# A change to a kernel

A Trainium2 kernel in raw Bass. Each change is traced through the code before it is run; then its result is given, and at the end why.

## The inputs

From the reference program:

~~~python
kernel_name = 'mk_audio_tower_d1_tok_audfeat1024_r4_d3783b'
~~~

The reference program's inputs, by name, type and shape:

~~~text
x: float32 [64, 250, 256]
L0_tok_W: float32 [256, 288]
L0_tok_b: float32 [256]
L0_attn_w_qkv: float32 [256, 768]
L0_attn_b_qkv: float32 [768]
L0_attn_w_out: float32 [256, 256]
L0_attn_b_out: float32 [256]
L0_ffn_ternary_weight: int32 [256, 256]
L0_ffn_bias: float32 [256]
L0_ffn_act_scale: float32 []
~~~

## The kernel

This version passes the check below. Parts that the changes do not touch are left out, as marked.

~~~python
from contextlib import ExitStack
import concourse.bass as bass
from concourse import mybir
ALU = mybir.AluOpType
ACT = mybir.ActivationFunctionType
AX = mybir.AxisListType
F32 = mybir.dt.float32
BF16 = mybir.dt.bfloat16
I32 = mybir.dt.int32
P = 128
POOL = 4
POS = 32
HEADS = 16
TOPK_SHARE = 0.1
EPS = 1e-5
ACT_MAX = 127.0
ROUND = 12582912.0
F32_MAX = 3.4028234e38
SETUP_BIASES = 10
C_ID, C_INV, C_EVEN, C_ODD, C_FF = 0, P, P + 1, P + 2, P + 3
C_ALL = C_FF + P
def audio_tower(nc, x, w_tok, b_tok, w_qkv, b_qkv, w_out, b_out, w_ffn, b_ffn, act_scale, consts, out):
    B, M, D = x.shape
    N = out.shape[1]
    T = B // 2
    HD = D // HEADS
    PAIRS = HEADS // 2
    TOP = int(TOPK_SHARE * N)
    CH = D // P
    SCALE = float(HD) ** -0.5
    FULL = N - 1 if M < POOL * N else N
    TAIL = M - POOL * FULL
    ROWS = 4
    U = 4
    LAST_LAG = 4
    FIRST_LOOPED = LAST_LAG + 2
    assert D == 2 * P and N == 63 and 2 * HD == 32 and 0 < TOP < 8 and TAIL > 0 and T % 4 == 0
    with ExitStack() as ctx:
        def sb(name, shape, dt=F32):
            return ctx.enter_context(nc.sbuf_tensor(name, shape, dt))
        def sem(name):
            return ctx.enter_context(nc.semaphore(name))
        cst = sb("cst", [P, C_ALL])
        w_tok_rows = sb("w_tok_rows", [P, CH, D + POS])
        w_tokT = sb("w_tokT", [P, CH, D])
        w_posT = sb("w_posT", [POS, D])
        wqkv = sb("wqkv", [P, CH, 3 * D])
        wo = sb("wo", [P, CH, D])
        tern_i = sb("tern_i", [P, CH, D], I32)
        tern_f = sb("tern_f", [P, CH, D])
        ternT = sb("ternT", [P, CH, D], BF16)
        rows = sb("rows", [1, 3 * D + 1])
        bqk = sb("bqk", [P, 2, CH])
        bv = sb("bv", [P, CH])
        bv_wide = sb("bv_wide", [P, CH, P])
        bk_par = sb("bk_par", [P, CH, 2])
        ones = sb("ones", [P, P])
        pos_bias = sb("pos_bias", [P, D])
        attn_bias = sb("attn_bias", [P, D])
        ffn_bias = sb("ffn_bias", [P, D])
        scl = sb("scl", [P, 8])
        ident = cst[:, C_ID:C_ID + P]
        X = sb("X", [P, 2, POOL * D])
# ... lines 64 to 76 left out
        top8 = sb("top8", [P, 2, HEADS, 8])
# ... lines 78 to 83 left out
        pr = sb("pr", [P, 2, HEADS, 64])
# ... lines 85 to 97 left out
        expo = sb("expo", [P, 1])
        psS = ctx.enter_context(nc.psum_tensor("psS", [P, ROWS, 512], F32))
        psQK = ctx.enter_context(nc.psum_tensor("psQK", [P, 4, P], F32))
        psB = ctx.enter_context(nc.psum_tensor("psB", [P, 3, 512], F32))
        ps_s = psS[:, :, 0:256]
        psT = psS[:, 0:2, :].rearrange("p b (j n) -> p (b j) n", n=P)
        ps_ff = psS[:, 2, 0:256]
        ps_v, ps_oT = psB[:, 0, 0:256], psB[:, 0, 256:512]
        ps_x, ps_n = psB[:, 1, 0:256], psB[:, 1, 256:512]
        ps_h, ps_ao = psB[:, 2, 0:256], psB[:, 2, 256:512]
        consts_in = sem("consts_in")
        tok_w_in = sem("tok_w_in")
        qkv_w_in = sem("qkv_w_in")
        out_w_in = sem("out_w_in")
        ffn_w_in = sem("ffn_w_in")
        rows_in = sem("rows_in")
        bias_in = sem("bias_in")
        cleared = sem("cleared")
        ones_set = sem("ones_set")
        zeroed = sem("zeroed")
        setup_ps = sem("setup_ps")
        setup_sb = sem("setup_sb")
        setup_dve = sem("setup_dve")
        x_in = [sem(f"x_in{i}") for i in range(2)]
# ... lines 122 to 124 left out
        xsT_done = sem("xsT_done")
        h_ps = sem("h_ps")
        h_done = sem("h_done")
# ... lines 128 to 134 left out
        hnT_done = sem("hnT_done")
# ... lines 136 to 138 left out
        v_done = sem("v_done")
        s_ps = sem("s_ps")
        s_done = sem("s_done")
        top8_done = sem("top8_done")
# ... lines 143 to 152 left out
        pT_done = sem("pT_done")
# ... lines 154 to 156 left out
        h2_done = sem("h2_done")
# ... lines 158 to 166 left out
        xiT_done = sem("xiT_done")
        ff_ps = sem("ff_ps")
        y_done = sem("y_done")
# ... lines 170 to 173 left out
        class Tile:
            def __init__(self, u, c):
                self.u, self.c = u, c
            def plus(self, d):
                return Tile(self.u, self.c + d)
            def exists(self):
                return not isinstance(self.u, int) or 0 <= U * self.u + self.c < T
            def has(self, back):
                return (self.c if not isinstance(self.u, int) else U * self.u + self.c) >= back
            def index(self):
                return self.u * U + self.c
            def count(self, back=0, per=1, less=0):
                return self.u * (U * per) + ((self.c - back + 1) * per - less)
            def uses(self, back, per):
                return self.u * (U // 2 * per) + ((self.c - back) // 2 + 1) * per
        def run_steps(eng, stages):
            ahead = max(d for d, _ in stages)
            trips = (T - ahead - FIRST_LOOPED) // U
            def step(n):
                for d, stage in stages:
                    if n.plus(d).exists():
                        stage(n.plus(d))
            for n in range(-ahead, FIRST_LOOPED):
                step(Tile(0, n))
            with eng.Fori(0, trips) as u:
                for n in range(U):
                    step(Tile(u, FIRST_LOOPED + n))
            for n in range(FIRST_LOOPED + trips * U, T + LAST_LAG):
                step(Tile(0, n))
        block = ctx.enter_context(nc.Block())
        @block.sync
        def _(sp):
            def load(t):
                slot = t.c % 2
                if t.has(2):
                    sp.wait_ge(xs_done, t.count(2))
                else:
                    sp.wait_ge(cleared, 1)
                for b in range(2):
                    sp.dma_start(X[64 * b:64 * b + FULL, slot, :], x_full[t.index(), b])\
                        .then_inc(x_in[slot], 16)
                sp.dma_start(X[FULL:P:64, slot, 0:TAIL * D], x_tail[t.index()]).then_inc(x_in[slot], 16)
            def store(t):
                slot = t.c % 2
                sp.wait_ge(y_done, t.count())
                for b in range(2):
                    sp.dma_start(out_t[t.index(), b], y[64 * b:64 * b + N, slot, :])\
                        .then_inc(y_out[slot], 16)
            run_steps(sp, [(5, load), (-4, store)])
            for slot in range(2):
                sp.wait_ge(y_out[slot], 2 * 16 * (T // 2))
        @block.gpsimd
        def _(pool):
            nc.gpsimd.memset(X[:, :, :], 0.0).then_inc(cleared, 1)
            nc.gpsimd.memset(expo[:, :], -0.5).then_inc(zeroed, 1)
            nc.gpsimd.memset(v[:, :, :, :, :, :], 0.0).then_inc(zeroed, 1)
            nc.gpsimd.memset(pr[:, :, :, :], 0.0).then_inc(zeroed, 1)
            pool.wait_ge(zeroed, 3)
            def pool_frames(t):
                slot = t.c % 2
                pool.wait_ge(x_in[slot], t.uses(0, 48))
                nc.gpsimd.tensor_tensor(X[:, slot, 0:2 * D], X[:, slot, 0:2 * D], X[:, slot, 2 * D:4 * D],
                                        ALU.add).then_inc(half_done, 1)
                if t.has(2):
                    pool.wait_ge(xsT_ps, t.count(2))
                pool.wait_ge(half_done, t.count())
                nc.gpsimd.tensor_tensor(xs[:, slot, :], X[:, slot, 0:D], X[:, slot, D:2 * D],
                                        ALU.add).then_inc(xs_done, 1)
            def rstd_1(t):
                slot = t.c % 2
                pool.wait_ge(ve1_done, t.count())
                if t.has(2):
                    pool.wait_ge(hn_done, t.count(2))
                nc.gpsimd.tensor_tensor(rstd1[:, slot:slot + 1], var_eps[:, slot, 0:1], expo[:, :],
                                        ALU.pow).then_inc(rstd1_done, 1)
            def residual_1(t):
                pool.wait_ge(h_done, t.count())
                if t.has(4):
                    pool.wait_ge(h2_done, t.count(4))
                nc.gpsimd.tensor_tensor(hb[:, t.c % 4, :], h[:, t.c % 2, :], attn_bias[:, :],
                                        ALU.add).then_inc(hb_done, 1)
            def subtract_shift(t):
                slot = t.c % 2
                pool.wait_ge(shift_done, t.count())
                pool.wait_ge(s_done, t.count())
                if t.has(2):
# ... lines 260 to 272 left out
            def rstd_2(t):
                slot = t.c % 2
                pool.wait_ge(ve2_done, t.count())
                if t.has(2):
                    pool.wait_ge(rq_done, t.count(2))
                nc.gpsimd.tensor_tensor(rstd2[:, slot:slot + 1], var_eps[:, slot, 1:2], expo[:, :],
                                        ALU.pow).then_inc(rstd2_done, 1)
            def residual_2(t):
                slot = t.c % 2
                pool.wait_ge(h2_done, t.count())
                if t.has(2):
                    pool.wait_ge(y_done, t.count(2))
                nc.gpsimd.tensor_tensor(h2b[:, slot, :], h2[:, slot, :], ffn_bias[:, :],
                                        ALU.add).then_inc(h2b_done, 1)
            run_steps(pool, [(-1, subtract_shift), (-4, residual_2), (1, rstd_1), (-1, keep_top),
                             (3, pool_frames), (-3, rstd_2), (1, residual_1)])
        @block.scalar
        def _(act):
            act.wait_ge(cleared, 1)
            act.dma_start(cst[:, :], consts).then_inc(consts_in, 16)
            act.dma_start(w_tok_rows[:, :, :], w_tok.rearrange("(c p) i -> p c i", p=P)).then_inc(tok_w_in, 16)
            act.dma_start(rows[0:1, 0:D], b_tok).then_inc(rows_in, 16)
            act.dma_start(rows[0:1, D:2 * D], b_out).then_inc(rows_in, 16)
            act.dma_start(rows[0:1, 2 * D:3 * D], b_ffn).then_inc(rows_in, 16)
            act.dma_start(rows[0:1, 3 * D:3 * D + 1], act_scale).then_inc(rows_in, 16)
            act.dma_start(wqkv[:, :, :], w_qkv.rearrange("(c p) o -> p c o", p=P)).then_inc(qkv_w_in, 16)
            b_cols = b_qkv.rearrange("(j c p) -> j p c", c=CH, p=P)
            for j in range(2):
                act.dma_start(bqk[:, j, :], b_cols[j], allow_slow_non_contiguous=True).then_inc(bias_in, 16)
            act.dma_start(bv[:, :], b_cols[2], allow_slow_non_contiguous=True).then_inc(bias_in, 16)
            act.dma_start(wo[:, :, :], w_out.rearrange("(c p) o -> p c o", p=P)).then_inc(out_w_in, 16)
            act.dma_start(tern_i[:, :, :], w_ffn.rearrange("(c p) i -> p c i", p=P)).then_inc(ffn_w_in, 16)
            nc.scalar.preload_act_table_set("natural_log_exp_and_others")
            act.wait_ge(bias_in, 48)
            act.wait_ge(consts_in, 16)
            for c in range(CH):
                for par in range(2):
                    nc.scalar.activation(bk_par[:, c, par:par + 1], bqk[:, 1, c:c + 1], ACT.Copy,
                                         scale=cst[:, C_EVEN + par:C_EVEN + par + 1]).then_inc(setup_sb, 1)
            act.wait_ge(setup_sb, 2 * CH)
            def copy_xsT(t):
                slot = t.c % 2
                act.wait_ge(xsT_ps, t.count())
                if t.has(2):
                    act.wait_ge(h_ps, t.count(2))
                nc.scalar.activation(xsT[:, slot, :, :], ps_x.rearrange("p (c n) -> p c n", c=CH),
                                     ACT.Copy).then_inc(xsT_done, 1)
            def copy_hnT(t):
                slot = t.c % 2
# ... lines 322 to 326 left out
            def bias_qk(t):
# ... lines 328 to 331 left out
                for c in range(CH):
                    nc.scalar.activation(q[:, slot, c, :], psQK[:, c, :], ACT.Identity,
                                         bias=bqk[:, 0, c:c + 1])
# ... lines 335 to 339 left out
                    last.then_inc(qk_done, 1)
            def copy_v(t):
                slot = t.c % 4
                act.wait_ge(v_ps, t.count())
# ... lines 344 to 382 left out
            def copy_oT(t):
# ... lines 384 to 387 left out
                nc.scalar.activation(oT[:, slot, :, :], ps_oT.rearrange("p (c n) -> p c n", c=CH),
                                     ACT.Copy).then_inc(oT_done, 1)
            act.wait_ge(zeroed, 3)
            run_steps(act, [(0, bias_qk), (0, copy_v), (-1, exp_all), (-3, copy_oT), (0, copy_s),
                            (1, copy_hnT), (2, copy_xsT), (-2, copy_pT), (0, exp_top), (0, log_den)])
        @block.vector
        def _(dve):
            nc.vector.memset(ones[:, :], 1.0).then_inc(ones_set, 1)
            dve.wait_ge(ones_set, 1)
            dve.wait_ge(ffn_w_in, 16)
            nc.vector.tensor_scalar(tern_f[:, :, :], tern_i[:, :, :], -1.0, None, ALU.add).then_inc(setup_dve, 1)
            dve.wait_ge(bias_in, 48)
            for c in range(CH):
                nc.vector.tensor_scalar(bv_wide[:, c, :], ones[:, :], bv[:, c:c + 1], None,
                                        ALU.mult).then_inc(setup_dve, 1)
            dve.wait_ge(setup_ps, 1)
            nc.vector.tensor_copy(w_tokT[:, :, :], psQK[:, :, :].rearrange("p (c a) n -> p c (a n)", c=CH))\
                .then_inc(setup_dve, 1)
            nc.vector.tensor_copy(w_posT[:, :], ps_oT[0:POS, :]).then_inc(setup_dve, 1)
            dve.wait_ge(setup_ps, 2)
            nc.vector.tensor_copy(pos_bias[:, :], ps_ao).then_inc(setup_dve, 1)
            dve.wait_ge(setup_ps, 3)
            nc.vector.tensor_copy(attn_bias[:, :], ps_n).then_inc(setup_dve, 1)
            nc.vector.tensor_copy(ffn_bias[:, :], ps_v).then_inc(setup_dve, 1)
            nc.vector.tensor_copy(scl[:, 0:1], psT[:, 0, 0:1]).then_inc(setup_dve, 1)
            nc.vector.tensor_copy(ternT[:, :, :], psT[:, 4:8, :].rearrange("p (c a) n -> p c (a n)", c=CH))\
                .then_inc(setup_dve, 1)
            dve.wait_ge(setup_dve, SETUP_BIASES)
            nc.vector.tensor_scalar(scl[:, 1:2], scl[:, 0:1], EPS, F32_MAX, ALU.max, ALU.min).then_inc(setup_dve, 1)
            nc.vector.tensor_tensor(scl[:, 2:3], scl[:, 0:1], scl[:, 0:1], ALU.is_equal).then_inc(setup_dve, 1)
            dve.wait_ge(setup_dve, SETUP_BIASES + 2)
            nc.vector.reciprocal(scl[:, 3:4], scl[:, 1:2]).then_inc(setup_dve, 1)
            nc.vector.tensor_tensor(scl[:, 4:5], scl[:, 1:2], scl[:, 2:3], ALU.mult).then_inc(setup_dve, 1)
            dve.wait_ge(setup_dve, SETUP_BIASES + 4)
            inv_scale, scale_back = scl[:, 3:4], scl[:, 4:5]
            def sum_top(t):
                slot = t.c % 2
                dve.wait_ge(etop_done, t.count())
                if t.has(2):
                    dve.wait_ge(lden_done, t.count(2))
                nc.vector.tensor_reduce(den[:, slot, :], etop[:, slot, :, :], AX.X, ALU.add)\
                    .then_inc(den_done, 1)
            def make_shift(t):
# ... lines 431 to 434 left out
                nc.vector.scalar_tensor_tensor(
                    out=shift[:, slot, :], in0=lden[:, slot, :], scalar=1.0 / SCALE,
                    in1=top8[:, slot, :, 0], op0=ALU.mult, op1=ALU.add).then_inc(shift_done, 1)
            def mask_top(t):
                slot = t.c % 2
                dve.wait_ge(s_done, t.count())
                dve.wait_ge(top8_done, t.count())
                if t.has(2):
# ... lines 443 to 519 left out
            def integers(t):
# ... lines 521 to 524 left out
                nc.vector.tensor_scalar(xiT[:, slot, :, :], ps_x.rearrange("p (c n) -> p c n", c=CH),
                                        ROUND - ACT_MAX, ROUND, ALU.max, ALU.subtract).then_inc(xiT_done, 1)
            def top_scores(t):
                slot = t.c % 2
                dve.wait_ge(s_done, t.count())
                if t.has(2):
                    dve.wait_ge(shift_done, t.count(2))
                    dve.wait_ge(mask_done, t.count(2))
                dve.nop(nofuse=True)
                for g in range(HEADS):
                    last = nc.vector.max(out=top8[:, slot, g, :], in_=s[:, slot, g, 0:N])
                last.then_inc(top8_done, 1)
            def shift_top(t):
                slot = t.c % 2
                dve.wait_ge(top8_done, t.count())
# ... lines 540 to 545 left out
            def finished(t):
# ... lines 547 to 551 left out
                nc.vector.scalar_tensor_tensor(
                    out=y[:, slot, :], in0=ps_ff, scalar=scale_back, in1=h2b[:, slot, :],
                    op0=ALU.mult, op1=ALU.add).then_inc(y_done, 1)
            run_steps(dve, [(-4, quant_scale), (-1, mask_top), (1, tokens), (-4, scaled), (1, statistics_1),
                            (-4, rounded), (1, moments_1), (1, variance_1), (-4, integers), (1, normalise),
                            (0, top_scores), (0, shift_top), (-3, attended), (0, sum_top),
                            (-3, statistics_2), (0, make_shift), (-3, moments_2), (-4, finished),
                            (-3, variance_2)])
        @block.tensor
        def _(pe):
            pe.wait_ge(consts_in, 16)
            pe.wait_ge(tok_w_in, 16)
            for c in range(CH):
                for o in range(CH):
                    nc.tensor.transpose(psQK[:, 2 * c + o, :], w_tok_rows[:, o, c * P:(c + 1) * P], ident)
            for o in range(CH):
                last = nc.tensor.transpose(ps_oT[0:POS, o * P:(o + 1) * P], w_tok_rows[:, o, D:D + POS], ident)
            last.then_inc(setup_ps, 1)
            pe.wait_ge(ones_set, 1)
            pe.wait_ge(rows_in, 64)
            pe.wait_ge(setup_dve, 5)
            nc.tensor.matmul(ps_ao, cst[0:POS, C_FF:C_FF + P], w_posT[:, :], start=True, stop=False)
            nc.tensor.matmul(ps_ao, ones[0:1, :], rows[0:1, 0:D], start=False, stop=True).then_inc(setup_ps, 1)
            pe.wait_ge(out_w_in, 16)
            for c in range(CH):
                nc.tensor.matmul(ps_n, bv_wide[:, c, :], wo[:, c, :], start=(c == 0), stop=False)
            nc.tensor.matmul(ps_n, ones[0:1, :], rows[0:1, D:2 * D], start=False, stop=True)
            nc.tensor.matmul(ps_v, ones[0:1, :], rows[0:1, 2 * D:3 * D], start=True, stop=True)
            nc.tensor.matmul(psT[:, 0, 0:1], ones[0:1, :], rows[0:1, 3 * D:3 * D + 1], start=True, stop=True)
            for c in range(CH):
                for o in range(CH):
                    last = nc.tensor.transpose(psT[:, 4 + 2 * c + o, :], tern_f[:, o, c * P:(c + 1) * P], ident)
            last.then_inc(setup_ps, 1)
            pe.wait_ge(qkv_w_in, 16)
            pe.wait_ge(setup_dve, SETUP_BIASES)
            def transpose_xs(t):
                pe.wait_ge(xs_done, t.count())
                if t.has(1):
                    pe.wait_ge(hnT_done, t.count(1))
                for c in range(CH):
                    last = nc.tensor.transpose(ps_x[:, c * P:(c + 1) * P], xs[:, t.c % 2, c * P:(c + 1) * P],
                                               ident)
                last.then_inc(xsT_ps, 1)
            def token_products(t):
                pe.wait_ge(xsT_done, t.count())
                if t.has(5):
                    pe.wait_ge(h2_done, t.count(5))
                for c in range(CH):
                    last = nc.tensor.matmul(ps_h, xsT[:, t.c % 2, c, :], w_tokT[:, c, :],
                                            start=(c == 0), stop=(c == CH - 1))
                last.then_inc(h_ps, 1)
            def transpose_hn(t):
                pe.wait_ge(hn_done, t.count())
                if t.has(5):
                    pe.wait_ge(xiT_done, t.count(5))
                for c in range(CH):
                    last = nc.tensor.transpose(ps_n[:, c * P:(c + 1) * P], hn[:, t.c % 2, c * P:(c + 1) * P],
                                               ident)
                last.then_inc(hnT_ps, 1)
            def queries_keys(t):
                slot = t.c % 2
                pe.wait_ge(hnT_done, t.count())
# ... lines 614 to 630 left out
            def score_chunk(t, c):
                slot = t.c % 2
                pe.wait_ge(qk_done, t.count(per=CH, less=CH - 1 - c))
                for r in range(ROWS):
                    at = slice(32 * r, 32 * r + 32)
                    for b in range(2):
                        last = nc.tensor.matmul(
                            ps_s[64 * b:64 * b + 64, r, c * P:(c + 1) * P],
                            q[at, slot, c, 64 * b:64 * b + 64],
                            k[at, slot, c, b, :, :].rearrange("p a n -> p (a n)"), start=True, stop=True)
                return last
            def scores_0(t):
                if t.has(1):
                    pe.wait_ge(s_done, t.count(1))
                if t.has(3):
                    pe.wait_ge(pT_done, t.count(3, per=2))
                if t.has(5):
                    pe.wait_ge(y_done, t.count(5))
                score_chunk(t, 0)
            def scores_1(t):
                score_chunk(t, 1).then_inc(s_ps, 1)
            def transpose_p(t):
                pe.wait_ge(p_done, t.count())
                if t.plus(2).exists():
                    pe.wait_ge(s_done, t.count(-2))
# ... lines 656 to 660 left out
            def weigh_v(t):
                slot = t.c % 2
                ahead = max(n for n in range(4) if t.plus(n).exists())
                pe.wait_ge(v_done, t.count(-ahead))
                pe.wait_ge(pT_done, t.count(per=2))
                for c in range(CH):
                    for b in range(2):
# ... lines 668 to 673 left out
            def project(t):
                pe.wait_ge(oT_done, t.count())
                if t.has(1):
                    pe.wait_ge(h2_done, t.count(1))
                if t.plus(4).exists():
                    pe.wait_ge(h_done, t.count(-4))
# ... lines 680 to 683 left out
            def transpose_xi(t):
                pe.wait_ge(xi_done, t.count())
                if t.plus(5).exists():
                    pe.wait_ge(xsT_done, t.count(-5))
                for c in range(CH):
                    last = nc.tensor.transpose(ps_x[:, c * P:(c + 1) * P], xi[:, t.c % 2, c * P:(c + 1) * P],
                                               ident)
                last.then_inc(xiT_ps, 1)
            def feed_forward(t):
                pe.wait_ge(xiT_done, t.count())
                if t.has(1):
                    pe.wait_ge(y_done, t.count(1))
                if t.plus(4).exists():
                    pe.wait_ge(s_done, t.count(-4))
# ... lines 698 to 701 left out
            run_steps(pe, [(1, token_products), (0, scores_0), (-3, weigh_v), (-4, transpose_xi),
                           (0, scores_1), (1, transpose_hn), (-4, feed_forward), (-3, project),
                           (2, transpose_xs), (-2, transpose_p), (1, queries_keys), (1, values)])
def position_constants(batch_tokens, tokens, frames):
    import numpy as np
    half = POS // 2
    freqs = np.exp(np.linspace(0.0, float(np.log(1000.0)), half, dtype=np.float32)).astype(np.float32)
    pos = np.arange(tokens, dtype=np.float32) / np.float32(max(1, tokens - 1))
    ang = np.clip(pos, 0.0, 1.0)[:, None] * freqs
    ff = np.concatenate([np.sin(ang), np.cos(ang)], axis=-1).astype(np.float32)
    c = np.zeros((P, C_ALL), np.float32)
    c[:, C_ID:C_ID + P] = np.eye(P, dtype=np.float32)
    count = np.minimum(POOL, frames - np.arange(tokens) * POOL).astype(np.float32)
    for b in range(2):
        c[64 * b:64 * b + tokens, C_INV] = 1.0 / count
        c[0:POS, C_FF + 64 * b:C_FF + 64 * b + tokens] = ff.T
    head = np.arange(P) // 16
    c[:, C_EVEN] = head % 2 == 0
    c[:, C_ODD] = head % 2 == 1
    return c
def kernel(**inputs):
# ... lines 723 to 725 left out
    names = ["x", "L0_tok_W", "L0_tok_b", "L0_attn_w_qkv", "L0_attn_b_qkv", "L0_attn_w_out", "L0_attn_b_out",
             "L0_ffn_ternary_weight", "L0_ffn_bias", "L0_ffn_act_scale"]
    rows = {"L0_tok_b", "L0_attn_b_out", "L0_ffn_bias", "L0_ffn_act_scale"}
    B, M, D = np.shape(inputs["x"])
    tokens = -(-M // POOL)
    nc = bacc.Bacc("TRN2", target_bir_lowering=False, num_devices=1)
    arrays, args = {}, []
    for name in names:
        a = np.ascontiguousarray(inputs[name])
        if name in rows:
            a = a.reshape(1, -1)
        arrays[f"in_{name}"] = a
        args.append(nc.dram_tensor(f"in_{name}", a.shape, mybir.dt.from_np(a.dtype), kind="ExternalInput").ap())
    a = position_constants(B, tokens, M)
    arrays["in_consts"] = a
    args.append(nc.dram_tensor("in_consts", a.shape, F32, kind="ExternalInput").ap())
    args.append(nc.dram_tensor("out_0", (B, tokens, D), F32, kind="ExternalOutput").ap())
# ... lines 743 to 746 left out
~~~

## The check

Each version is built for the chip and then run in the instruction-level simulator with its race detector on. The run must end, and the outputs must be finite and agree with the reference within bounds. A version can fail by a data race, a semaphore race, a deadlock, NaN or inf, wrong values, a read of memory that it has not written, or a refusal by the build. The simulator fills memory that was never written with NaN and refuses most reads of bytes that still belong to an earlier tile.

## Change 1, to the kernel above

~~~diff
--- before.py
+++ after.py
@@ -16,10 +16,9 @@
 ACT_MAX = 127.0
 ROUND = 12582912.0
 F32_MAX = 3.4028234e38
-SETUP_BIASES = 10
 C_ID, C_INV, C_EVEN, C_ODD, C_FF = 0, P, P + 1, P + 2, P + 3
 C_ALL = C_FF + P
-def audio_tower(nc, x, w_tok, b_tok, w_qkv, b_qkv, w_out, b_out, w_ffn, b_ffn, act_scale, consts, out):
+def audio_tower(nc, x, w_tok, w_pos, w_qkv, b_qkv, w_out, w_ffn, bias_rows, consts, out):
     B, M, D = x.shape
     N = out.shape[1]
     T = B // 2
@@ -32,7 +31,7 @@
     TAIL = M - POOL * FULL
     ROWS = 4
     U = 4
-    LAST_LAG = 4
+    LAST_LAG = 3
     FIRST_LOOPED = LAST_LAG + 2
     assert D == 2 * P and N == 63 and 2 * HD == 32 and 0 < TOP < 8 and TAIL > 0 and T % 4 == 0
     with ExitStack() as ctx:
@@ -41,17 +40,14 @@
         def sem(name):
             return ctx.enter_context(nc.semaphore(name))
         cst = sb("cst", [P, C_ALL])
-        w_tok_rows = sb("w_tok_rows", [P, CH, D + POS])
         w_tokT = sb("w_tokT", [P, CH, D])
-        w_posT = sb("w_posT", [POS, D])
+        w_posT = sb("w_posT", [POS + 1, D])
         wqkv = sb("wqkv", [P, CH, 3 * D])
         wo = sb("wo", [P, CH, D])
         tern_i = sb("tern_i", [P, CH, D], I32)
-        tern_f = sb("tern_f", [P, CH, D])
         ternT = sb("ternT", [P, CH, D], BF16)
-        rows = sb("rows", [1, 3 * D + 1])
-        bqk = sb("bqk", [P, 2, CH])
-        bv = sb("bv", [P, CH])
+        rows = sb("rows", [1, 2 * D + 1])
+        b_cols = sb("b_cols", [P, 3, CH])
         bv_wide = sb("bv_wide", [P, CH, P])
         bk_par = sb("bk_par", [P, CH, 2])
         ones = sb("ones", [P, P])
@@ -106,18 +102,20 @@
         ps_x, ps_n = psB[:, 1, 0:256], psB[:, 1, 256:512]
         ps_h, ps_ao = psB[:, 2, 0:256], psB[:, 2, 256:512]
         consts_in = sem("consts_in")
+        pos_w_in = sem("pos_w_in")
         tok_w_in = sem("tok_w_in")
+        cols_in = sem("cols_in")
         qkv_w_in = sem("qkv_w_in")
         out_w_in = sem("out_w_in")
         ffn_w_in = sem("ffn_w_in")
         rows_in = sem("rows_in")
-        bias_in = sem("bias_in")
-        cleared = sem("cleared")
+        cleared = [sem(f"cleared{i}") for i in range(2)]
         ones_set = sem("ones_set")
         zeroed = sem("zeroed")
         setup_ps = sem("setup_ps")
         setup_sb = sem("setup_sb")
         setup_dve = sem("setup_dve")
+        setup_bias = sem("setup_bias")
         x_in = [sem(f"x_in{i}") for i in range(2)]
         half_done = sem("half_done")
         xs_done = sem("xs_done")
@@ -180,6 +178,8 @@
                 return not isinstance(self.u, int) or 0 <= U * self.u + self.c < T
             def has(self, back):
                 return (self.c if not isinstance(self.u, int) else U * self.u + self.c) >= back
+            def first(self):
+                return isinstance(self.u, int) and self.index() == 0
             def index(self):
                 return self.u * U + self.c
             def count(self, back=0, per=1, less=0):
@@ -208,7 +208,7 @@
                 if t.has(2):
                     sp.wait_ge(xs_done, t.count(2))
                 else:
-                    sp.wait_ge(cleared, 1)
+                    sp.wait_ge(cleared[slot], 1)
                 for b in range(2):
                     sp.dma_start(X[64 * b:64 * b + FULL, slot, :], x_full[t.index(), b])\
                         .then_inc(x_in[slot], 16)
@@ -219,16 +219,17 @@
                 for b in range(2):
                     sp.dma_start(out_t[t.index(), b], y[64 * b:64 * b + N, slot, :])\
                         .then_inc(y_out[slot], 16)
-            run_steps(sp, [(5, load), (-4, store)])
+            run_steps(sp, [(5, load), (-3, store)])
             for slot in range(2):
                 sp.wait_ge(y_out[slot], 2 * 16 * (T // 2))
         @block.gpsimd
         def _(pool):
-            nc.gpsimd.memset(X[:, :, :], 0.0).then_inc(cleared, 1)
-            nc.gpsimd.memset(expo[:, :], -0.5).then_inc(zeroed, 1)
-            nc.gpsimd.memset(v[:, :, :, :, :, :], 0.0).then_inc(zeroed, 1)
-            nc.gpsimd.memset(pr[:, :, :, :], 0.0).then_inc(zeroed, 1)
-            pool.wait_ge(zeroed, 3)
+            nc.gpsimd.memset(X[:, 0, :], 0.0).then_inc(cleared[0], 1)
+            nc.gpsimd.memset(v[:, 0:2, :, :, :, :], 0.0).then_inc(zeroed, 1)
+            nc.gpsimd.memset(v[:, 2:4, :, :, :, :], 0.0).then_inc(zeroed, 1)
+            def wait_zeros(t):
+                if t.first():
+                    pool.wait_ge(zeroed, 4)
             def pool_frames(t):
                 slot = t.c % 2
                 pool.wait_ge(x_in[slot], t.uses(0, 48))
@@ -247,6 +248,8 @@
                 nc.gpsimd.tensor_tensor(rstd1[:, slot:slot + 1], var_eps[:, slot, 0:1], expo[:, :],
                                         ALU.pow).then_inc(rstd1_done, 1)
             def residual_1(t):
+                if t.first():
+                    pool.wait_ge(setup_bias, 1)
                 pool.wait_ge(h_done, t.count())
                 if t.has(4):
                     pool.wait_ge(h2_done, t.count(4))
@@ -280,36 +283,36 @@
             def residual_2(t):
                 slot = t.c % 2
                 pool.wait_ge(h2_done, t.count())
+                if t.first():
+                    pool.wait_ge(setup_bias, 2)
                 if t.has(2):
                     pool.wait_ge(y_done, t.count(2))
                 nc.gpsimd.tensor_tensor(h2b[:, slot, :], h2[:, slot, :], ffn_bias[:, :],
                                         ALU.add).then_inc(h2b_done, 1)
-            run_steps(pool, [(-1, subtract_shift), (-4, residual_2), (1, rstd_1), (-1, keep_top),
-                             (3, pool_frames), (-3, rstd_2), (1, residual_1)])
+            run_steps(pool, [(1, wait_zeros), (-1, subtract_shift), (0, residual_1), (1, rstd_1),
+                             (-3, residual_2), (-1, keep_top), (3, pool_frames), (-2, rstd_2)])
         @block.scalar
         def _(act):
-            act.wait_ge(cleared, 1)
             act.dma_start(cst[:, :], consts).then_inc(consts_in, 16)
-            act.dma_start(w_tok_rows[:, :, :], w_tok.rearrange("(c p) i -> p c i", p=P)).then_inc(tok_w_in, 16)
-            act.dma_start(rows[0:1, 0:D], b_tok).then_inc(rows_in, 16)
-            act.dma_start(rows[0:1, D:2 * D], b_out).then_inc(rows_in, 16)
-            act.dma_start(rows[0:1, 2 * D:3 * D], b_ffn).then_inc(rows_in, 16)
-            act.dma_start(rows[0:1, 3 * D:3 * D + 1], act_scale).then_inc(rows_in, 16)
+            act.dma_start(w_posT[:, :], w_pos).then_inc(pos_w_in, 16)
+            act.dma_start(w_tokT[:, :, :], w_tok.rearrange("(c p) o -> p c o", p=P)).then_inc(tok_w_in, 16)
             act.dma_start(wqkv[:, :, :], w_qkv.rearrange("(c p) o -> p c o", p=P)).then_inc(qkv_w_in, 16)
-            b_cols = b_qkv.rearrange("(j c p) -> j p c", c=CH, p=P)
-            for j in range(2):
-                act.dma_start(bqk[:, j, :], b_cols[j], allow_slow_non_contiguous=True).then_inc(bias_in, 16)
-            act.dma_start(bv[:, :], b_cols[2], allow_slow_non_contiguous=True).then_inc(bias_in, 16)
+            act.dma_start(b_cols[:, :, :], b_qkv.rearrange("p (j c) -> p j c", c=CH)).then_inc(cols_in, 16)
             act.dma_start(wo[:, :, :], w_out.rearrange("(c p) o -> p c o", p=P)).then_inc(out_w_in, 16)
-            act.dma_start(tern_i[:, :, :], w_ffn.rearrange("(c p) i -> p c i", p=P)).then_inc(ffn_w_in, 16)
+            act.dma_start(rows[:, :], bias_rows).then_inc(rows_in, 16)
+            act.dma_start(tern_i[:, :, :], w_ffn.rearrange("(c p) o -> p c o", p=P)).then_inc(ffn_w_in, 16)
             nc.scalar.preload_act_table_set("natural_log_exp_and_others")
-            act.wait_ge(bias_in, 48)
-            act.wait_ge(consts_in, 16)
-            for c in range(CH):
-                for par in range(2):
-                    nc.scalar.activation(bk_par[:, c, par:par + 1], bqk[:, 1, c:c + 1], ACT.Copy,
-                                         scale=cst[:, C_EVEN + par:C_EVEN + par + 1]).then_inc(setup_sb, 1)
-            act.wait_ge(setup_sb, 2 * CH)
+            def mask_bias(t):
+                if not t.first():
+                    return
+                act.wait_ge(cols_in, 16)
+                act.wait_ge(consts_in, 16)
+                for c in range(CH):
+                    for par in range(2):
+                        nc.scalar.activation(bk_par[:, c, par:par + 1], b_cols[:, 1, c:c + 1], ACT.Copy,
+                                             scale=cst[:, C_EVEN + par:C_EVEN + par + 1]).then_inc(setup_sb, 1)
+                act.wait_ge(setup_sb, 2 * CH)
+                act.wait_ge(zeroed, 4)
             def copy_xsT(t):
                 slot = t.c % 2
                 act.wait_ge(xsT_ps, t.count())
@@ -331,7 +334,7 @@
                     act.wait_ge(s_ps, t.count(2))
                 for c in range(CH):
                     nc.scalar.activation(q[:, slot, c, :], psQK[:, c, :], ACT.Identity,
-                                         bias=bqk[:, 0, c:c + 1])
+                                         bias=b_cols[:, 0, c:c + 1])
                     for par in range(2):
                         last = nc.scalar.activation(
                             k[:, slot, c, :, par, :], psQK[:, CH + c, :].rearrange("p (b n) -> p b n", b=2),
@@ -387,39 +390,47 @@
                     act.wait_ge(ao_ps, t.count(2))
                 nc.scalar.activation(oT[:, slot, :, :], ps_oT.rearrange("p (c n) -> p c n", c=CH),
                                      ACT.Copy).then_inc(oT_done, 1)
-            act.wait_ge(zeroed, 3)
-            run_steps(act, [(0, bias_qk), (0, copy_v), (-1, exp_all), (-3, copy_oT), (0, copy_s),
-                            (1, copy_hnT), (2, copy_xsT), (-2, copy_pT), (0, exp_top), (0, log_den)])
+            run_steps(act, [(0, mask_bias), (0, bias_qk), (-1, copy_pT), (0, copy_v), (-1, exp_all),
+                            (-2, copy_oT), (0, copy_s), (1, copy_hnT), (2, copy_xsT), (0, exp_top),
+                            (0, log_den)])
         @block.vector
         def _(dve):
+            nc.vector.memset(X[:, 1, :], 0.0).then_inc(cleared[1], 1)
             nc.vector.memset(ones[:, :], 1.0).then_inc(ones_set, 1)
-            dve.wait_ge(ones_set, 1)
-            dve.wait_ge(ffn_w_in, 16)
-            nc.vector.tensor_scalar(tern_f[:, :, :], tern_i[:, :, :], -1.0, None, ALU.add).then_inc(setup_dve, 1)
-            dve.wait_ge(bias_in, 48)
-            for c in range(CH):
-                nc.vector.tensor_scalar(bv_wide[:, c, :], ones[:, :], bv[:, c:c + 1], None,
-                                        ALU.mult).then_inc(setup_dve, 1)
-            dve.wait_ge(setup_ps, 1)
-            nc.vector.tensor_copy(w_tokT[:, :, :], psQK[:, :, :].rearrange("p (c a) n -> p c (a n)", c=CH))\
-                .then_inc(setup_dve, 1)
-            nc.vector.tensor_copy(w_posT[:, :], ps_oT[0:POS, :]).then_inc(setup_dve, 1)
-            dve.wait_ge(setup_ps, 2)
-            nc.vector.tensor_copy(pos_bias[:, :], ps_ao).then_inc(setup_dve, 1)
-            dve.wait_ge(setup_ps, 3)
-            nc.vector.tensor_copy(attn_bias[:, :], ps_n).then_inc(setup_dve, 1)
-            nc.vector.tensor_copy(ffn_bias[:, :], ps_v).then_inc(setup_dve, 1)
-            nc.vector.tensor_copy(scl[:, 0:1], psT[:, 0, 0:1]).then_inc(setup_dve, 1)
-            nc.vector.tensor_copy(ternT[:, :, :], psT[:, 4:8, :].rearrange("p (c a) n -> p c (a n)", c=CH))\
-                .then_inc(setup_dve, 1)
-            dve.wait_ge(setup_dve, SETUP_BIASES)
-            nc.vector.tensor_scalar(scl[:, 1:2], scl[:, 0:1], EPS, F32_MAX, ALU.max, ALU.min).then_inc(setup_dve, 1)
-            nc.vector.tensor_tensor(scl[:, 2:3], scl[:, 0:1], scl[:, 0:1], ALU.is_equal).then_inc(setup_dve, 1)
-            dve.wait_ge(setup_dve, SETUP_BIASES + 2)
-            nc.vector.reciprocal(scl[:, 3:4], scl[:, 1:2]).then_inc(setup_dve, 1)
-            nc.vector.tensor_tensor(scl[:, 4:5], scl[:, 1:2], scl[:, 2:3], ALU.mult).then_inc(setup_dve, 1)
-            dve.wait_ge(setup_dve, SETUP_BIASES + 4)
+            nc.vector.memset(expo[:, :], -0.5).then_inc(zeroed, 1)
+            nc.vector.memset(pr[:, :, :, :], 0.0).then_inc(zeroed, 1)
             inv_scale, scale_back = scl[:, 3:4], scl[:, 4:5]
+            def token_bias(t):
+                if not t.first():
+                    return
+                dve.wait_ge(setup_ps, 1)
+                nc.vector.tensor_copy(pos_bias[:, :], ps_ao).then_inc(setup_dve, 1)
+                dve.wait_ge(setup_dve, 1)
+            def attention_bias(t):
+                if not t.first():
+                    return
+                dve.wait_ge(cols_in, 16)
+                dve.wait_ge(ones_set, 1)
+                for c in range(CH):
+                    nc.vector.tensor_scalar(bv_wide[:, c, :], ones[:, :], b_cols[:, 2, c:c + 1], None,
+                                            ALU.mult).then_inc(setup_dve, 1)
+                dve.wait_ge(setup_ps, 2)
+                nc.vector.tensor_copy(attn_bias[:, :], ps_n).then_inc(setup_bias, 1)
+            def ffn_constants(t):
+                if not t.first():
+                    return
+                dve.wait_ge(setup_ps, 3)
+                nc.vector.tensor_copy(ffn_bias[:, :], ps_oT).then_inc(setup_bias, 1)
+                nc.vector.tensor_copy(scl[:, 0:1], ps_v[:, 0:1]).then_inc(setup_bias, 1)
+                dve.wait_ge(ffn_w_in, 16)
+                nc.vector.tensor_scalar(ternT[:, :, :], tern_i[:, :, :], -1.0, None, ALU.add).then_inc(setup_bias, 1)
+                dve.wait_ge(setup_bias, 4)
+                nc.vector.tensor_scalar(scl[:, 1:2], scl[:, 0:1], EPS, F32_MAX, ALU.max, ALU.min).then_inc(setup_bias, 1)
+                nc.vector.tensor_tensor(scl[:, 2:3], scl[:, 0:1], scl[:, 0:1], ALU.is_equal).then_inc(setup_bias, 1)
+                dve.wait_ge(setup_bias, 6)
+                nc.vector.reciprocal(scl[:, 3:4], scl[:, 1:2]).then_inc(setup_bias, 1)
+                nc.vector.tensor_tensor(scl[:, 4:5], scl[:, 1:2], scl[:, 2:3], ALU.mult).then_inc(setup_bias, 1)
+                dve.wait_ge(setup_bias, 8)
             def sum_top(t):
                 slot = t.c % 2
                 dve.wait_ge(etop_done, t.count())
@@ -438,7 +449,7 @@
             def mask_top(t):
                 slot = t.c % 2
                 dve.wait_ge(s_done, t.count())
-                dve.wait_ge(top8_done, t.count())
+                dve.wait_ge(top8_done, t.count(per=2))
                 if t.has(2):
                     dve.wait_ge(p_done, t.count(2))
                 nc.vector.tensor_tensor(
@@ -524,19 +535,22 @@
                     dve.wait_ge(ff_ps, t.count(2))
                 nc.vector.tensor_scalar(xiT[:, slot, :, :], ps_x.rearrange("p (c n) -> p c n", c=CH),
                                         ROUND - ACT_MAX, ROUND, ALU.max, ALU.subtract).then_inc(xiT_done, 1)
-            def top_scores(t):
-                slot = t.c % 2
+            def top_half(t, i):
+                for g in range(i * HEADS // 2, (i + 1) * HEADS // 2):
+                    last = nc.vector.max(out=top8[:, t.c % 2, g, :], in_=s[:, t.c % 2, g, 0:N])
+                last.then_inc(top8_done, 1)
+            def top_scores_0(t):
                 dve.wait_ge(s_done, t.count())
                 if t.has(2):
                     dve.wait_ge(shift_done, t.count(2))
                     dve.wait_ge(mask_done, t.count(2))
                 dve.nop(nofuse=True)
-                for g in range(HEADS):
-                    last = nc.vector.max(out=top8[:, slot, g, :], in_=s[:, slot, g, 0:N])
-                last.then_inc(top8_done, 1)
+                top_half(t, 0)
+            def top_scores_1(t):
+                top_half(t, 1)
             def shift_top(t):
                 slot = t.c % 2
-                dve.wait_ge(top8_done, t.count())
+                dve.wait_ge(top8_done, t.count(per=2))
                 if t.has(2):
                     dve.wait_ge(den_done, t.count(2))
                 nc.vector.tensor_tensor(
@@ -552,38 +566,35 @@
                 nc.vector.scalar_tensor_tensor(
                     out=y[:, slot, :], in0=ps_ff, scalar=scale_back, in1=h2b[:, slot, :],
                     op0=ALU.mult, op1=ALU.add).then_inc(y_done, 1)
-            run_steps(dve, [(-4, quant_scale), (-1, mask_top), (1, tokens), (-4, scaled), (1, statistics_1),
-                            (-4, rounded), (1, moments_1), (1, variance_1), (-4, integers), (1, normalise),
-                            (0, top_scores), (0, shift_top), (-3, attended), (0, sum_top),
-                            (-3, statistics_2), (0, make_shift), (-3, moments_2), (-4, finished),
-                            (-3, variance_2)])
+            run_steps(dve, [(1, token_bias), (0, attention_bias), (-3, quant_scale), (-1, mask_top), (1, tokens), (-3, scaled),
+                            (1, statistics_1), (-3, rounded), (1, moments_1), (1, variance_1),
+                            (-3, integers), (1, normalise), (0, top_scores_0),
+                            (-2, attended), (0, top_scores_1), (-2, statistics_2), (0, shift_top),
+                            (-2, moments_2), (-3, finished), (-2, variance_2), (0, sum_top),
+                            (0, make_shift), (0, ffn_constants)])
         @block.tensor
         def _(pe):
             pe.wait_ge(consts_in, 16)
-            pe.wait_ge(tok_w_in, 16)
-            for c in range(CH):
-                for o in range(CH):
-                    nc.tensor.transpose(psQK[:, 2 * c + o, :], w_tok_rows[:, o, c * P:(c + 1) * P], ident)
-            for o in range(CH):
-                last = nc.tensor.transpose(ps_oT[0:POS, o * P:(o + 1) * P], w_tok_rows[:, o, D:D + POS], ident)
-            last.then_inc(setup_ps, 1)
-            pe.wait_ge(ones_set, 1)
-            pe.wait_ge(rows_in, 64)
-            pe.wait_ge(setup_dve, 5)
-            nc.tensor.matmul(ps_ao, cst[0:POS, C_FF:C_FF + P], w_posT[:, :], start=True, stop=False)
-            nc.tensor.matmul(ps_ao, ones[0:1, :], rows[0:1, 0:D], start=False, stop=True).then_inc(setup_ps, 1)
-            pe.wait_ge(out_w_in, 16)
-            for c in range(CH):
-                nc.tensor.matmul(ps_n, bv_wide[:, c, :], wo[:, c, :], start=(c == 0), stop=False)
-            nc.tensor.matmul(ps_n, ones[0:1, :], rows[0:1, D:2 * D], start=False, stop=True)
-            nc.tensor.matmul(ps_v, ones[0:1, :], rows[0:1, 2 * D:3 * D], start=True, stop=True)
-            nc.tensor.matmul(psT[:, 0, 0:1], ones[0:1, :], rows[0:1, 3 * D:3 * D + 1], start=True, stop=True)
-            for c in range(CH):
-                for o in range(CH):
-                    last = nc.tensor.transpose(psT[:, 4 + 2 * c + o, :], tern_f[:, o, c * P:(c + 1) * P], ident)
-            last.then_inc(setup_ps, 1)
-            pe.wait_ge(qkv_w_in, 16)
-            pe.wait_ge(setup_dve, SETUP_BIASES)
+            pe.wait_ge(pos_w_in, 16)
+            nc.tensor.matmul(ps_ao, cst[0:POS + 1, C_FF:C_FF + P], w_posT[:, :], start=True, stop=True)\
+                .then_inc(setup_ps, 1)
+            def attention_bias(t):
+                if not t.first():
+                    return
+                pe.wait_ge(out_w_in, 16)
+                pe.wait_ge(rows_in, 16)
+                pe.wait_ge(setup_dve, 1 + CH)
+                pe.wait_ge(hnT_done, t.count())
+                for c in range(CH):
+                    nc.tensor.matmul(ps_n, bv_wide[:, c, :], wo[:, c, :], start=(c == 0), stop=False)
+                nc.tensor.matmul(ps_n, ones[0:1, :], rows[0:1, 0:D], start=False, stop=True).then_inc(setup_ps, 1)
+                pe.wait_ge(v_done, t.count())
+                nc.tensor.matmul(ps_oT, ones[0:1, :], rows[0:1, D:2 * D], start=True, stop=True)
+                nc.tensor.matmul(ps_v[:, 0:1], ones[0:1, :], rows[0:1, 2 * D:2 * D + 1], start=True, stop=True)\
+                    .then_inc(setup_ps, 1)
+            def weights_in(t):
+                if t.first():
+                    pe.wait_ge(qkv_w_in, 16)
             def transpose_xs(t):
                 pe.wait_ge(xs_done, t.count())
                 if t.has(1):
@@ -594,16 +605,19 @@
                 last.then_inc(xsT_ps, 1)
             def token_products(t):
                 pe.wait_ge(xsT_done, t.count())
-                if t.has(5):
-                    pe.wait_ge(h2_done, t.count(5))
+                if t.first():
+                    pe.wait_ge(tok_w_in, 16)
+                    pe.wait_ge(setup_dve, 1)
+                if t.has(4):
+                    pe.wait_ge(h2_done, t.count(4))
                 for c in range(CH):
                     last = nc.tensor.matmul(ps_h, xsT[:, t.c % 2, c, :], w_tokT[:, c, :],
                                             start=(c == 0), stop=(c == CH - 1))
                 last.then_inc(h_ps, 1)
             def transpose_hn(t):
                 pe.wait_ge(hn_done, t.count())
-                if t.has(5):
-                    pe.wait_ge(xiT_done, t.count(5))
+                if t.has(4):
+                    pe.wait_ge(xiT_done, t.count(4))
                 for c in range(CH):
                     last = nc.tensor.transpose(ps_n[:, c * P:(c + 1) * P], hn[:, t.c % 2, c * P:(c + 1) * P],
                                                ident)
@@ -642,17 +656,17 @@
             def scores_0(t):
                 if t.has(1):
                     pe.wait_ge(s_done, t.count(1))
-                if t.has(3):
-                    pe.wait_ge(pT_done, t.count(3, per=2))
-                if t.has(5):
-                    pe.wait_ge(y_done, t.count(5))
+                if t.has(2):
+                    pe.wait_ge(pT_done, t.count(2, per=2))
+                if t.has(4):
+                    pe.wait_ge(y_done, t.count(4))
                 score_chunk(t, 0)
             def scores_1(t):
                 score_chunk(t, 1).then_inc(s_ps, 1)
             def transpose_p(t):
                 pe.wait_ge(p_done, t.count())
-                if t.plus(2).exists():
-                    pe.wait_ge(s_done, t.count(-2))
+                if t.plus(1).exists():
+                    pe.wait_ge(s_done, t.count(-1))
                 for i in range(2):
                     for j in range(4 * i, 4 * i + 4):
                         last = nc.tensor.transpose(
@@ -660,7 +674,7 @@
                     last.then_inc(pT_ps, 1)
             def weigh_v(t):
                 slot = t.c % 2
-                ahead = max(n for n in range(4) if t.plus(n).exists())
+                ahead = max(n for n in range(3) if t.plus(n).exists())
                 pe.wait_ge(v_done, t.count(-ahead))
                 pe.wait_ge(pT_done, t.count(per=2))
                 for c in range(CH):
@@ -675,16 +689,16 @@
                 pe.wait_ge(oT_done, t.count())
                 if t.has(1):
                     pe.wait_ge(h2_done, t.count(1))
-                if t.plus(4).exists():
-                    pe.wait_ge(h_done, t.count(-4))
+                if t.plus(3).exists():
+                    pe.wait_ge(h_done, t.count(-3))
                 for c in range(CH):
                     last = nc.tensor.matmul(ps_ao, oT[:, t.c % 2, c, :], wo[:, c, :],
                                             start=(c == 0), stop=(c == CH - 1))
                 last.then_inc(ao_ps, 1)
             def transpose_xi(t):
                 pe.wait_ge(xi_done, t.count())
-                if t.plus(5).exists():
-                    pe.wait_ge(xsT_done, t.count(-5))
+                if t.plus(4).exists():
+                    pe.wait_ge(xsT_done, t.count(-4))
                 for c in range(CH):
                     last = nc.tensor.transpose(ps_x[:, c * P:(c + 1) * P], xi[:, t.c % 2, c * P:(c + 1) * P],
                                                ident)
@@ -693,16 +707,17 @@
                 pe.wait_ge(xiT_done, t.count())
                 if t.has(1):
                     pe.wait_ge(y_done, t.count(1))
-                if t.plus(4).exists():
-                    pe.wait_ge(s_done, t.count(-4))
+                if t.plus(3).exists():
+                    pe.wait_ge(s_done, t.count(-3))
                 for c in range(CH):
                     last = nc.tensor.matmul(ps_ff, xiT[:, t.c % 2, c, :], ternT[:, c, :],
                                             start=(c == 0), stop=(c == CH - 1))
                 last.then_inc(ff_ps, 1)
-            run_steps(pe, [(1, token_products), (0, scores_0), (-3, weigh_v), (-4, transpose_xi),
-                           (0, scores_1), (1, transpose_hn), (-4, feed_forward), (-3, project),
-                           (2, transpose_xs), (-2, transpose_p), (1, queries_keys), (1, values)])
-def position_constants(batch_tokens, tokens, frames):
+            run_steps(pe, [(1, token_products), (0, attention_bias), (0, scores_0), (-2, weigh_v),
+                           (-3, transpose_xi), (0, scores_1), (-2, project), (1, transpose_hn),
+                           (-3, feed_forward), (1, weights_in), (1, queries_keys), (2, transpose_xs),
+                           (-1, transpose_p), (1, values)])
+def position_constants(tokens, frames):
     import numpy as np
     half = POS // 2
     freqs = np.exp(np.linspace(0.0, float(np.log(1000.0)), half, dtype=np.float32)).astype(np.float32)
@@ -716,6 +731,7 @@
         c[64 * b:64 * b + tokens, C_INV] = 1.0 / count
         c[0:POS, C_FF + 64 * b:C_FF + 64 * b + tokens] = ff.T
     head = np.arange(P) // 16
+    c[POS, C_FF:C_FF + P] = 1.0
     c[:, C_EVEN] = head % 2 == 0
     c[:, C_ODD] = head % 2 == 1
     return c
@@ -723,22 +739,27 @@
     import numpy as np
     import concourse.bacc as bacc
     from concourse.bass_utils import run_bass_kernel_spmd
-    names = ["x", "L0_tok_W", "L0_tok_b", "L0_attn_w_qkv", "L0_attn_b_qkv", "L0_attn_w_out", "L0_attn_b_out",
-             "L0_ffn_ternary_weight", "L0_ffn_bias", "L0_ffn_act_scale"]
-    rows = {"L0_tok_b", "L0_attn_b_out", "L0_ffn_bias", "L0_ffn_act_scale"}
     B, M, D = np.shape(inputs["x"])
     tokens = -(-M // POOL)
+    w_tok = np.asarray(inputs["L0_tok_W"]).T
+    row = [np.asarray(inputs[n]).reshape(1, -1) for n in ("L0_attn_b_out", "L0_ffn_bias", "L0_ffn_act_scale")]
+    laid_out = {
+        "x": inputs["x"],
+        "w_tok": w_tok[:D],
+        "w_pos": np.concatenate([w_tok[D:], np.asarray(inputs["L0_tok_b"]).reshape(1, -1)]),
+        "w_qkv": inputs["L0_attn_w_qkv"],
+        "b_qkv": np.asarray(inputs["L0_attn_b_qkv"]).reshape(-1, P).T,
+        "w_out": inputs["L0_attn_w_out"],
+        "w_ffn": np.asarray(inputs["L0_ffn_ternary_weight"]).T,
+        "bias_rows": np.concatenate(row, axis=1),
+        "consts": position_constants(tokens, M),
+    }
     nc = bacc.Bacc("TRN2", target_bir_lowering=False, num_devices=1)
     arrays, args = {}, []
-    for name in names:
-        a = np.ascontiguousarray(inputs[name])
-        if name in rows:
-            a = a.reshape(1, -1)
+    for name, a in laid_out.items():
+        a = np.ascontiguousarray(a)
         arrays[f"in_{name}"] = a
         args.append(nc.dram_tensor(f"in_{name}", a.shape, mybir.dt.from_np(a.dtype), kind="ExternalInput").ap())
-    a = position_constants(B, tokens, M)
-    arrays["in_consts"] = a
-    args.append(nc.dram_tensor("in_consts", a.shape, F32, kind="ExternalInput").ap())
     args.append(nc.dram_tensor("out_0", (B, tokens, D), F32, kind="ExternalOutput").ap())
     audio_tower(nc, *args)
     r = run_bass_kernel_spmd(nc, [arrays], core_ids=[0])
~~~

### Trace

1. Hunks in order.
- Signature, host layout: `w_pos`, `bias_rows`, `w_tok` and `w_ffn` transposed on the host; `w_tok_rows`, `tern_f`, `bqk`, `bv` gone; `b_cols` [P,3,CH] new; `rows` is 2D+1; `w_posT` has 33 rows.
- `LAST_LAG` 4 to 3.
- Semaphores: `bias_in` out; `pos_w_in`, `cols_in`, `setup_bias` in; `cleared` is a pair.
- `Tile.first()` added.
- sync: `cleared[slot]`, store at -3.
- gpsimd: X slot 0 and v cleared; `wait_zeros`; `setup_bias` waits in the residuals; new order.
- scalar: DMAs reordered, `mask_bias` a stage, `copy_pT` at -1 and before `exp_all` and `copy_s`.
- vector: X slot 1, `ones`, `expo`, `pr` memsets; `token_bias`, `attention_bias`, `ffn_constants` stages; top-8 in halves.
- tensor: one setup matmul; `attention_bias` stage over banks psB 1 and 0; waits moved by one tile; new order.
- constants: row POS of the C_FF block set to 1.

2. Are clears and zeros ordered? X slot 0 is cleared on Pool and slot 1 on DVE, and load waits `cleared[slot]` for t=0 and t=1. `zeroed` gets 2 increments from Pool and 2 from DVE; every wait is for 4, the total, so no partial count can satisfy it. `rstd_1(0)` reads `expo` in Pool step -1, after `wait_zeros(0)` in the same step. Act waits 4 in `mask_bias(0)`, before `copy_v(0)`. These are closed.

3. Position bias. PE waits `consts_in` and `pos_w_in`, then multiplies `cst[0:33, ...]` by `w_posT` (33 rows), K=33; row 32 of the block is 1 and the last row of `w_pos` is `b_tok`. DVE waits `setup_ps` 1, copies `ps_ao`, and increments `setup_dve` to 1. `token_products(0)` writes `ps_h`, the same bank, after `pe.wait_ge(setup_dve, 1)`. DVE's later use of `cst` follows `setup_ps` 1, which PE reaches only after `consts_in`. No fault here.

4. Attention bias, step 0. DVE makes two `bv_wide` writes, `setup_dve` 2 and 3; PE waits 1+CH = 3. PE also waits `hnT_done` 1, and `token_products(1)` just before has waited `xsT_done` 2, so both readers of psB bank 1 are finished. After the `ps_n` group, DVE waits `setup_ps` 2 and copies. The next writer of bank 1 is `transpose_hn(1)` in step 0, behind `pe.wait_ge(hn_done, t.count())` = 2. `normalise(1)` is after `attention_bias(0)` in the DVE list, and the PSUM page of the Trainium skill gives VectorE a strict FIFO queue. The `ps_n` copy is thus protected.

5. The feed-forward constants use psB bank 0. PE, step 0: `pe.wait_ge(v_done, t.count())` = 1, then `ps_oT` and `ps_v[:, 0:1]` are written, `setup_ps` 3. The second `start=True` clears bits and not data, so `ps_oT` survives. DVE reads both in `ffn_constants(0)`, which is the last entry of DVE step 0:
`tensor_copy(ffn_bias, ps_oT)`, `tensor_copy(scl[:, 0:1], ps_v[:, 0:1])`.
Who writes bank 0 next? `values(1)`, the last stage of PE step 0, whose result is `ps_v`.

6. What orders `values(1)` after these reads? PE step 0 runs: token_products(1), attention_bias(0), scores_0(0), scores_1(0), transpose_hn(1), queries_keys(1), transpose_xs(2), values(1). The printed DVE dependence is `hn_done` 2, from `normalise(1)`. After it DVE still has top_scores_0(0), top_scores_1(0), shift_top(0), sum_top(0), make_shift(0), and only then `ffn_constants(0)`. The only semaphore that announces the copies is `setup_bias`, new in this change; PE never waits on it. The body of `values` is left out, but the diff does not change it, so it cannot name `setup_bias`.

7. Could chance timing put the read first? `sum_top(0)` waits `etop_done` 1, from Act's `exp_top(0)`, which comes after `copy_xsT(2)` in Act step 0. That waits `xsT_ps` 3, from `transpose_xs(2)`, the PE stage just before `values(1)`. PE can therefore proceed into `values(1)` while the DVE still lies behind a max/exponent/sum chain. The write of `ps_v` and the DVE read of `ps_v[:, 0:1]` have no edge in either direction, and the `ps_oT` read is in the same bank. The PSUM page says two engines on one bank and quadrant collide. This is an unordered pair on every schedule; a tolerated order would put a V value into `scl[:, 0:1]`.

8. Rest of the ternary path: `ternT` is written on DVE at step 0 and `setup_bias` 4 is awaited; its first reader `feed_forward(0)` is at step 3 behind `xiT_done`. Pool's `setup_bias` 1 and 2 match `attn_bias` and `ffn_bias` in DVE order. `int32` in, bf16 out in SBUF is an ordinary conversion of small values.

9. Lag shifts on PE. `transpose_p(0)` at step 1 waits `p_done` 1 and `pe.wait_ge(s_done, t.count(-1))` = 2. Act at step 1 runs bias_qk(1), copy_pT(0), copy_v(1), exp_all(0), copy_s(1). `copy_pT` is partly left out; its name and `pT_ps` say that it consumes the transposes of its tile. If so, `copy_pT(0)` waits for `transpose_p(0)`, which waits for `s_done` 2 from `copy_s(1)`, later on the same in-order Act queue. In the old list `copy_pT` stood at -2, after `copy_s`. This is a second fault, a hang at step 1.

10. Which is met first? `ffn_constants(0)` needs work of step 0 or earlier (on Act up to exp_top, log_den), `setup_ps` 3 and the weight DMA. None of these lies behind `copy_pT(0)` of step 1, so DVE reaches the conflicting read even though Act stops in step 1.

11. The remaining halves of top-8: `top8_done` gets 2 per tile and the waits use `per=2`; the `sum_top` order after `shift_top` is kept. Store at -3 matches `finished` at -3, and `LAST_LAG` 3 drains it. Nothing more turns up.

12. Weighing: the bank 0 conflict between `values(1)` and `ffn_constants(0)` arises in step 0 and is unordered on all schedules; the Act/PE cycle follows in step 1. The forecast is a race report on `ps_v`, with a hang as the alternative should the detector not speak first.

Verdict before the run: it fails with a data race (chance of passing: 3 in 100).

### Result

The version failed with a data race.

~~~text
PsumBankConflict: PSUM bank conflict (core 0): DVE READ(psB) and the earlier PE WRITE(psB) both use PSUM bank 5, partitions 0-31, and nothing orders them: the earlier instruction is PE instruction #67 and engine DVE is only synchronized with PE instructions through #60.
Prior Instruction I-2120 :  PE Matmult out=[dt.float32@psB_set+128:[[1536, 64], [1, 128]]] in=[dt.float32@wqkv_set+1280:[[1536, 128], [32, 8], [1, 16]], dt.float32@hnT_set+448:[[512, 128], [1, 64]]] start_tensor_calc=False stop_tensor_calc=True tile_size=(128, 64) tile_position=(0, 0) 
Current Instruction I-1168 : DVE TensorCopy wait:S[setup_ps]>=3 out=[dt.float32@ffn_bias_set:[[256, 128], [1, 256]]] in=[dt.float32@psB_set+256:[[1536, 128], [1, 256]]]  update:S[setup_bias]++1
~~~

## Trying a fix

Steps 5 to 7 found it: PE #67, writing `psB` offset 128, is `values(1)`; DVE's copy into `ffn_bias` is `ffn_constants(0)`, synchronized only through PE #60. PE needs `setup_bias` 3 first. Step 9's `copy_pT` cycle needs offset -2, matching `scores_0`'s wait.

~~~diff
--- before.py
+++ after.py
@@ -391,5 +391,5 @@
                 nc.scalar.activation(oT[:, slot, :, :], ps_oT.rearrange("p (c n) -> p c n", c=CH),
                                      ACT.Copy).then_inc(oT_done, 1)
-            run_steps(act, [(0, mask_bias), (0, bias_qk), (-1, copy_pT), (0, copy_v), (-1, exp_all),
+            run_steps(act, [(0, mask_bias), (0, bias_qk), (-2, copy_pT), (0, copy_v), (-1, exp_all),
                             (-2, copy_oT), (0, copy_s), (1, copy_hnT), (2, copy_xsT), (0, exp_top),
                             (0, log_den)])
@@ -593,4 +593,7 @@
                 nc.tensor.matmul(ps_v[:, 0:1], ones[0:1, :], rows[0:1, 2 * D:2 * D + 1], start=True, stop=True)\
                     .then_inc(setup_ps, 1)
+            def constants_read(t):
+                if t.first():
+                    pe.wait_ge(setup_bias, 3)
             def weights_in(t):
                 if t.first():
@@ -717,5 +720,5 @@
                            (-3, transpose_xi), (0, scores_1), (-2, project), (1, transpose_hn),
                            (-3, feed_forward), (1, weights_in), (1, queries_keys), (2, transpose_xs),
-                           (-1, transpose_p), (1, values)])
+                           (-1, transpose_p), (0, constants_read), (1, values)])
 def position_constants(tokens, frames):
     import numpy as np
~~~

Count 3 covers the `ffn_bias` and `scl` copies, so `values(1)` writes after both reads. DVE's way to them needs PE only up to `transpose_xs(2)`, which precedes the new wait, so it adds no cycle. At -2, `copy_pT` consumes transposes issued one step earlier and still feeds `weigh_v` and `scores_0` in its own step. The risk left is in unprinted waits whose distances may not suit the shorter lags. Chance of passing: 84 in 100.

The patched version passed the check.

The run confirms that the three hunks together pass; the patched version was not run on a chip. The wait cures the bank conflict. It gives up the overlap of `values(1)` with DVE's step 0 up to the two copies. The -2 hunk delays `copy_pT` by one step; it rests on left-out lines, was tested only with the wait, and is not proven necessary. DVE could also make both copies earlier, before `normalise(1)`, whose `hn_done` 2 PE awaits before `values(1)`.

## Why change 1 failed

The message reports two engines on one bank and quadrant with nothing ordering them; the Trainium skill's PSUM page gives the rule for the chip: two engines on one bank and quadrant at once raise PSUM_COLLISION, even on disjoint columns, and a colliding read can return wrong data. One side must therefore wait for the other.

The kernel before the change had that order from `pe.wait_ge(setup_dve, SETUP_BIASES)` before `run_steps`. SETUP_BIASES is 10, and the ten increments include the copies of `ps_v` and `psT`.

The kernel could fail on a chip whenever the accesses overlap, and a late read could also put a V value into `scl` (not run).

The trace in hindsight. Steps 5 to 7 decided it: bank 0 of `psB`, the PE order ending in `values(1)`, and no PE wait on `setup_bias`. The result bears out step 6, which could only infer what the left-out body of `values` waits for. It also bears out step 10's order, since the conflict is reported before any hang.

The second fault, step 9's hang between `copy_pT(0)` and `copy_s(1)`, was not run on its own. It rests on the left-out body of `copy_pT`. The patched version does not have it: at step 1 no `copy_pT` stands before `copy_s(1)`, and at step 2 `copy_pT(0)` needs `transpose_p(0)`, which waits for `p_done` 1 and for `s_done` 2. The latter comes from `copy_s(1)`, one step earlier on the Act queue. The lines that raise `p_done` are left out, so for that wait only the passing run speaks.

To carry over. When a one-time setup result in a shared PSUM bank moves from a prologue into the pipelined steps, find the wait that makes the bank's next access by another engine follow the last setup read. Also check that the reading engine can reach that read without anything that the waiting engine issues after the wait.
